# A change to a kernel

A Trainium2 kernel in raw Bass. Each change is traced through the code before it is run; then its result is given, and at the end why.

## The inputs

From the reference program:

~~~python
kernel_name = 'mk_vit_tower_d2_tok_img768_r4_bd6747'
~~~

The reference program's inputs, by name, type and shape:

~~~text
x: float32 [16, 3, 96, 96]
L0_tok_ln_gamma: float32 [3840]
L0_tok_ln_beta: float32 [3840]
L0_tok_W: float32 [192, 3840]
L0_tok_b: float32 [192]
L0_attn_Wqkv: float32 [576, 192]
L0_attn_Wproj: float32 [192, 192]
L0_attn_bproj: float32 [192]
L0_attn_s_q: float32 []
L0_attn_s_k: float32 []
L0_attn_s_v: float32 []
L0_attn_s_attn: float32 []
L0_attn_s_after: float32 []
L0_ffn_router_w: float32 [192, 8]
L0_ffn_router_b: float32 [8]
L0_ffn_w1: float32 [8, 192, 512]
L0_ffn_w2: float32 [8, 192, 512]
L0_ffn_w3: float32 [8, 512, 192]
L1_attn_ln1_w: float32 [192]
L1_attn_ln1_b: float32 [192]
L1_attn_ln2_w: float32 [192]
L1_attn_ln2_b: float32 [192]
L1_attn_in_proj_w: float32 [902, 192]
L1_attn_conv_w: float32 [512, 4]
L1_attn_conv_b: float32 [512]
L1_attn_dt_bias: float32 [6]
L1_attn_A_log: float32 [6]
L1_attn_D_skip: float32 [6]
L1_attn_ssm_norm_w: float32 [384]
L1_attn_out_proj_w: float32 [192, 384]
L1_attn_fc1_w: float32 [768, 192]
L1_attn_fc2_w: float32 [192, 384]
L1_ffn_router_w: float32 [8, 192]
L1_ffn_Wg: float32 [8, 768, 192]
L1_ffn_Wu: float32 [8, 768, 192]
L1_ffn_Wd: float32 [8, 192, 768]
~~~

## The kernel

This version passes the check below. Parts that the changes do not touch are left out, as marked.

~~~python
from contextlib import ExitStack
import numpy as np
import concourse.bass as bass
from concourse import mybir
ALU = mybir.AluOpType
ACT = mybir.ActivationFunctionType
F32 = mybir.dt.float32
BF16 = mybir.dt.bfloat16
I32 = mybir.dt.int32
U32 = mybir.dt.uint32
AX = mybir.AxisListType
P = 128
IMGS, CH, SIDE, PATCH = 16, 3, 96, 16
GRID = SIDE // PATCH
NTOK = GRID * GRID
T = IMGS * NTOK
TT = (T + P - 1) // P
TPAD = TT * P
LAST = T - (TT - 1) * P
D, DH, DM = 192, 96, 2
HB = IMGS // 2 * NTOK
WIN = GRID + 1
NWIN = IMGS * WIN * WIN
NCH = CH * 2 * 4
NALL = NCH + CH * 2
RING = 12
KTOK = PATCH * PATCH * CH * 5
PAIRS = IMGS // 2
HEADS, HD = 12, 16
HH = HEADS // 2
QLO, QHI, AHI = -4.0, 3.0, 7.0
MAGIC = 12582912.0
EPS = 1e-5
E = 8
SSH, SSD, SSN = 6, 64, 64
DI = SSH * SSD
DC = 4
HP = DI // P
SEG = NTOK + DC - 1
H = 64
M1_HALVES = (T + E * (H - 1)) // H
M1_TILES = M1_HALVES // 2
M2_TILES = (2 * T + E * (P - 1)) // P
M1_H, M2_H = 512, 768
REM = D - P
DW = 2 * P
M1_BUFS, M1_LOW, M2_BUFS = 12, 9, 6
W_LOADS, C_LOADS = 5, 2
AHEAD = 4
KEPT = 2
MAMBA_AT, ATTENTION_AT = 23 * 1024, 72 * 1024
WARM_ROWS = (3, 2)
AT_LAG, WARM_PAIR, WARM_LAST = 4, 2, 3
WARM_START, WARM_SCORES, WARM_SORTED, WARM_NORM = 8, 2, (9, 10), 14
WARM_SCAN, WARM_GATE = (6, 2, 3), 6
MIX_POOL = (1, 3, 5, 6, 7)
MIX_DVE = tuple(j for j in range(PAIRS) if j not in MIX_POOL)
OUT_BANK = (4, 2, 6, 7, 1)
WARM_FILL = (4, 2)
WARM_FIRST = (0, 4, 6, 6, 3)
WEFF = (3, 6, 9, 12)
TILE_BANK = (4, 5, 6, 7, 1)
KEPT_BANK = (4, 0, 6, 7, 1)
LG_BANK = (3, 4)
SUMS = 8
DX = D + 2
SUMS_AHEAD = 3
ORDER = (TT - 1,) + tuple(range(TT - 1))
N_CONST = 46
W2 = 2 * HH * NTOK
HG = HEADS // 4
OW = HG * NTOK
QE_ACT = 4
SEGW = SSH * NTOK
SPLITS = ((0, P, slice(REM, P)), (REM, D, slice(0, REM)))
Q_RUNS = ((0, 0, DH), (1, DH, 2 * DH), (0, 2 * DH, 3 * DH), (1, 3 * DH, 4 * DH))
V_RUNS = ((0, 2 * D, 3 * D),)
IN_RUNS = ((0, 0, 2 * P), (1, 2 * P, DI), (0, DI, DI + P), (1, DI + P, 2 * DI + P), (0, 2 * DI + P, 2 * DI + P + SSH))
FC_RUNS = ((0, 0, DI), (1, DI, 2 * DI))
RW_RUNS = ((0, 0, E),)
IN_PAIRS = ((DI, DI + P), (0, DI + 2 * P), (P, 2 * P))
def token_sums(eng, src, row, tot, step):
    w = src.rearrange("p y (r x) -> p (y r) x", x=WIN)
    step(eng.tensor_tensor(row[:].rearrange("p y r x -> p (y r) x"), w[:, :, 0:GRID], w[:, :, 1:WIN], ALU.add))
    r = row[:].rearrange("p y (b r) x -> p y b (r x)", r=WIN)
    t = tot[:, 0:T].rearrange("p (b n) -> p b n", n=NTOK)
    step(eng.tensor_tensor(t, r[:, 0, :, 0:NTOK], r[:, 0, :, GRID:GRID + NTOK], ALU.add))
    step(eng.tensor_tensor(t, t, r[:, 1, :, 0:NTOK], ALU.add))
    step(eng.tensor_tensor(t, t, r[:, 1, :, GRID:GRID + NTOK], ALU.add))
    for wy in range(2):
        for xh in range(2):
            half = slice(64 * xh, 64 * xh + 64)
            c = src[half, 1 - wy].rearrange("p (b r x) -> p b r x", r=WIN, x=WIN)
            c = c[:, :, wy:wy + GRID, 1 - xh:1 - xh + GRID]
            th = tot[half, 0:T].rearrange("p (b r x) -> p b r x", r=GRID, x=GRID)
            step(eng.tensor_tensor(th, th, c, ALU.add))
def build(nc, A, out):
    with ExitStack() as ctx:
        def sb(name, shape, dt=F32, scope=ctx):
            return scope.enter_context(nc.sbuf_tensor(name, shape, dt))
        ps = ctx.enter_context(nc.psum_tensor("ps", [P, 8, 512], F32))
        def row_of(b, n, parts=P):
            return ps[0:parts, b:b + n, :].rearrange("p b n -> p (b n)")
        def two_halves(b, parts=P):
            return ps[0:parts, b:b + 2, 0:HB]
        def scratch(name, rows, cols, dt):
            return nc.dram_tensor(name, (rows, cols), dt, kind="Internal").ap()
        token_x = [scratch("token_x0", TPAD, DW, F32), scratch("token_x1", TPAD, DW, F32)]
        token_y = [scratch("token_y0", TPAD + M1_TILES * P, D, BF16),
                   scratch("token_y1", 2 * TPAD + M2_TILES * P, D, F32)]
        ident = sb("ident", [P, P])
        identb = sb("identb", [P, P], BF16)
        ones = sb("ones", [P, P])
        onesb = sb("onesb", [P, P], BF16)
        earlier = sb("earlier", [P, P], BF16)
# ... lines 116 to 132 left out
        minus = sb("minus", [P, E - 1])
        busy = sb("busy", [P, 512], BF16)
        UP, DOWN = 3 * M1_H, M1_H // P * D
        early = sb("early", [P, UP + DOWN])
# ... lines 137 to 268 left out
        KEPT_AFTER = ((2, 3), (4, 9))
# ... lines 270 to 293 left out
        S = {n: ctx.enter_context(nc.semaphore(n)) for n in """
# ... lines 295 to 306 left out
        MOE = (dict(n=M1_TILES, hid=M1_H, k=1, w12=A["m1_w12"], w3=A["m1_w3"], before=0, bufs=M1_BUFS, slots=H),
# ... lines 308 to 312 left out
        GROUPS = [0, len(MOE[0]["groups"])]
        RESTS = [0, len(MOE[0]["groups"]) - 1]
        EARLY_PIECE = ("d_w0", "d_w1_wb10", "d_w2_wb11")
        ARRIVED = [f"d_wb{b}" for b in range(10)] + ["d_w1_wb10", "d_w2_wb11"]
        def weights_here(m, j):
            b, uses = weight_uses(m, j)
            if m == 0 and b >= E:
                return S[ARRIVED[b]], 16 * C_LOADS + (16 if b >= 10 else 0)
            return S[ARRIVED[b]], 16 * W_LOADS * uses
        def weight_uses(m, j):
            b = j % MOE[m]["bufs"]
            uses = j // MOE[m]["bufs"] + 1
            if m == 1:
                uses += len(range(b, M1_HALVES, M1_BUFS))
            return b, uses
        def rows_gathered(m, i):
            lo, hi = MOE[m]["groups"][i]
            rows = hi - lo
            if m == 1 and i < len(MOE[0]["groups"]):
                lo, hi = MOE[0]["groups"][i]
                rows += hi - lo
            return 16 * rows
        def scattered(m):
            return 8 * (M1_TILES - KEPT) if m == 1 else 0
        N_ATT, N_SSM, N_PROJ, N_FIRST = 16 * 25, 16 * 40, 16 * 8, 14
        def weighted_at(t):
            return 5 * TT + t + 1 + max(t - 2, 0)
        def final_at(t):
            return 5 * TT + (2 * t + 4 if t < TT - 2 else TT + t + 1)
        block = ctx.enter_context(nc.Block())
        @block.sync
        def _(sp):
            def load(dst, src, s):
                sp.dma_start(dst, src).then_inc(S[s], 16)
# ... lines 347 to 357 left out
            def rows_of(dst, name, lo, hi, cols, at, s):
                src = A[name]
                while lo < hi:
                    m, p = divmod(lo, DH)
                    n = min(hi - lo, DH - p)
                    load(dst[at:at + n, cols[0]:cols[1]], src[p:p + n, m, cols[2]:cols[3]], s)
                    lo, at = lo + n, at + n
            def split(dst, name, runs, s, shift=0):
                for v, c0, c1 in runs:
                    lo, hi, part = SPLITS[v]
                    cols = (c0 - shift, c1 - shift, c0, c1)
                    rows_of(dst[:, 0], name, lo, hi, cols, 0, s)
                    rows_of(dst[:, 1], name, (hi, 0)[v], (D, lo)[v], cols, part.start, s)
# ... lines 371 to 378 left out
            for dst, name in ((ln1, "ln1"), (ln2, "ln2")):
                for v in range(2):
                    lo, hi, _ = SPLITS[v]
                    at = 0
                    while lo < hi:
                        m, p = divmod(lo, DH)
                        n = min(hi - lo, DH - p)
                        sp.dma_start(dst[at:at + n, :, v], A[name][p:p + n, :, m],
                                     allow_slow_non_contiguous=True).then_inc(S["d_ssm"], 16)
                        lo, at = lo + n, at + n
            for dst, name in ((convw, "convw"), (convb, "convb"), (dskip, "dskip"), (dtb, "dtb"), (alog, "alog"),
# ... lines 390 to 412 left out
            def copied_weights(j, e):
                b, _ = weight_uses(0, j)
                up, down = wbuf[0][b]
                own = w1[:, bass.ds(e, 1), :].rearrange("p e n -> p (e n)")
                sp.dma_start(up, own[:, 0:UP]).then_inc(S[ARRIVED[b]], 16)
                sp.dma_start(down, own[:, UP:UP + DOWN].rearrange("p (c d) -> p c d", d=D)).then_inc(S[ARRIVED[b]], 16)
            def token_rows(m):
                sp.wait_ge(S["v_xn"], TT * (2 if m == 0 else 6))
                rows = token_x[m].rearrange("(t p) d -> p t d", p=P)
                load(rows[:, :, 0:D], xn[:], "d_tx")
                load(rows[:, :, D:DW], xn[:, :, P:D], "d_tx")
            def later_experts(m, first):
                r = MOE[m]
                for j in range(first, M1_HALVES if m == 0 else r["n"]):
# ... lines 427 to 431 left out
                    if j < E:
                        expert_weights(m, j)
                        continue
                    if m == 0 and j == E:
                        for i in range(E):
                            sp.wait_ge(*weights_here(0, i))
                    if m == 0 and j == M1_BUFS:
                        for i in range(E, M1_BUFS):
                            sp.wait_ge(*weights_here(0, i))
                    e = sp.value_load(te[0:1, j - E:j - E + 1], min_val=0, max_val=E - 1)
                    if m == 0 and j < M1_BUFS:
                        copied_weights(j, e)
                    else:
                        expert_weights(m, j, e)
            def results(m):
                r = MOE[m]
                for b in range(2):
                    sp.wait_ge(d_y[b], 8 * (r["n"] - KEPT) + scattered(m))
                for k in range(r["k"]):
                    y = token_y[m][k * TPAD:(k + 1) * TPAD, :].rearrange("(t p) d -> p t d", p=P)
                    s = ("d_yg", "d_yg2")[k]
                    load(yg[m][:, k, 0:TT - 1, :], y[:, 0:TT - 1], s)
                    load(yg[m][0:LAST, k, TT - 1, :], y[0:LAST, TT - 1], s)
            sp.wait_ge(S["p_ht"], TT)
            zeros = (busy[:, 0:D], busy[:].bitcast(F32)[:, 0:D])
            for m in range(2):
                for k in range(MOE[m]["k"]):
# ... lines 459 to 488 left out
        def _(pool):
            g = nc.gpsimd
            made = [0]
            def const(ins):
                made[0] += 1
                ins.then_inc(S["g_const"], 1)
                pool.wait_ge(S["g_const"], made[0])
# ... lines 496 to 505 left out
            for xh in range(2):
                twice = weff[64 * xh:64 * xh + 64].rearrange("p (c k) d -> p c k d", k=8)
                const(g.memset(twice[:, :, 3 - xh:6 - xh:2, D:D + 1], 2.0))
            const(g.memset(busy[:], 0.0))
            const(g.affine_select(out=ident[:], in_=ones[:], compare_op=ALU.is_equal, fill=0.0, base=0,
                                  pattern=[[-1, P]], channel_multiplier=1))
# ... lines 512 to 517 left out
            def step(ins):
                n_sq[0] += 1
                ins.then_inc(S["g_sq"], 1)
                pool.wait_ge(S["g_sq"], n_sq[0])
# ... lines 522 to 553 left out
            const(g.iota(iota_e[:], pattern=[[1, E]], base=0, channel_multiplier=0,
                         allow_small_or_imprecise_dtypes=True))
            const(g.iota(iota_t[:], pattern=[[1, M2_TILES - E], [-1, E - 1]], base=E - 2, channel_multiplier=0,
                         allow_small_or_imprecise_dtypes=True))
            def iota(out, pattern, base=0, channel_multiplier=0):
                const(g.iota(out, pattern=pattern, base=base, channel_multiplier=channel_multiplier,
                             allow_small_or_imprecise_dtypes=True))
            iota(neg_r[:], [[-1, P]])
            const(g.tensor_scalar(neg_r[:], neg_r[:], 1.0 / P, None, ALU.mult))
# ... lines 563 to 585 left out
                def gather(j):
                    g.indirect_dma_start(
                        xg[:, j, :], None, token_x[m],
                        bass.IndirectOffsetOnAxis(ap=src_id[:, j:j + 1], axis=0))\
                        .then_inc(S[f"d_xg{r['group_of'][j]}"], 16)
                def scatter(j):
                    pool.wait_ge(S["a_y"], j + 1 + before)
                    g.indirect_dma_start(
                        token_y[m], bass.IndirectOffsetOnAxis(ap=row_id[:, j:j + 1], axis=0),
                        ysb[m][:, j % 2, :], None).then_inc(d_y[j % 2], 16)
# ... lines 596 to 627 left out
        def _(act):
# ... lines 629 to 667 left out
            def deviation(i, t, twice=False):
                act.wait_ge(S["v_mv"], TT * (i - 1) + t + 1)
                a.activation(std[:, t:t + 1], mv[:, t, 1:2], ACT.Sqrt,
                             bias=eps2_t[:] if twice else eps_t[:], scale=1.0 + EPS if twice else 1.0)\
                    .then_inc(S["a_std"], 1)
            def deviations(i, twice=False):
                for t in range(TT):
                    deviation(i, t, twice)
            def transposed(i, padded=False, ln=None):
# ... lines 677 to 685 left out
                else:
                    act.wait_ge(S["d_ssm"], N_SSM)
                    a.activation(dst, src, ACT.Identity, bias=ln[:, 1, 0:1],
                                 scale=ln[:, 0, 0:1]).then_inc(S["a_xt"], 1)
            transposed(1, padded=True)
            act.wait_ge(S["v_cs"], 4)
            act.wait_ge(S["g_const"], N_CONST)
            def scaled(r):
                act.wait_ge(S["p_qk"], r + 1)
                a.activation(qf[:, r, :].rearrange("p (b n) -> p b n", b=2),
                             two_halves((4, 0)[r // 2] + 2 * (r % 2), DH), ACT.Identity,
                             bias=magic_t[0:DH, :], scale=rsc[0:DH, r // 2:r // 2 + 1]).then_inc(S["a_qf"], 1)
            def masked(hh):
                a.activation(qe[:, 1, :, hh, :], qi[:, 1, :].rearrange("p (b n) -> p b n", n=NTOK), ACT.Identity,
                             bias=mask_off[:, hh:hh + 1], scale=head_mask[:, hh:hh + 1]).then_inc(S["a_qe"], 1)
            def values(q):
                act.wait_ge(S["p_v"], q + 1)
                a.activation(vf[:, 4 * q:4 * q + 4].rearrange("p (b j) d -> p b (j d)", j=2),
                             ps[:, 4 + 2 * q:6 + 2 * q, 0:2 * D], ACT.Identity,
                             bias=magic_t[:], scale=rsc[:, 2:3]).then_inc(S["a_vf"], 1)
            def lower_values(q):
                act.wait_ge(S["v_vc"], q + 1)
                a.activation(vi[64:P, 4 * q:4 * q + 4, :, 1, :],
                             vc[64:P, 4 * q:4 * q + 4].rearrange("p j (h d) -> p j h d", d=HD), ACT.Identity,
                             bias=neg_magic[64:P, :]).then_inc(S["a_vi"], 1)
# ... lines 711 to 721 left out
            def rounded(q):
                act.wait_ge(S["p_av"], 2 * q + 2)
                a.activation(of[:, 2 * OW * q:2 * OW * (q + 1)], ps[:, 4 + q, 0:2 * OW],
                             ACT.Identity, bias=magic_t[:], scale=c_sc[:, 1:2]).then_inc(S["a_of"], 1)
# ... lines 726 to 741 left out
            def experts(m):
                r = MOE[m]
                n, half, before = r["n"], r["hid"] // 2, r["before"]
                def tokens_across(t):
                    act.wait_ge(S["p_rt"], TT * m + t + 1)
                    act.wait_ge(S["g_pad"], 2)
                    cols = P if t < TT - 1 else LAST
                    a.copy(xt[:, :, t * P:t * P + cols],
                           ps[:, 2 * (t % 2), 0:2 * P].rearrange("p (m c) -> p m c", m=DM)[:, :, 0:cols])\
                        .then_inc(S["a_rx"], 1)
# ... lines 752 to 760 left out
                def gathered(i):
                    lo, hi = r["groups"][i]
                    act.wait_ge(S["p_gt"], 2 * (GROUPS[m] + i) + 1)
                    a.copy(xgt_of[m][:, 0, lo * P:hi * P], ps[:, 6, 0:(hi - lo) * P]).then_inc(S["a_gt"], 1)
                def silu(j, s):
                    act.wait_ge(S["p_gu"], j * 2 + (s + 1 + 2 * before))
                    gates = ps[:, 2 * s, 0:half]
                    if m == 0:
                        gates = ps[:, 2 * (j % 2), s * half:s * half + half]
                        if j >= 1:
                            act.wait_ge(S["v_ht"], 2 * (j - 1) + s + 1)
                    a.activation(sg[:, s, 0:half], gates, ACT.Silu).then_inc(S["a_sg"], 1)
                def result(j):
                    act.wait_ge(S["p_y"], j + (1 + before))
                    if j >= 2:
                        act.wait_ge(d_y[j % 2], j // 2 * 16 + scattered(m))
                    a.copy(ysb[m][:, j % 2, :], ps[:, 4 + (j % 2 if m == 1 else 0), 0:D]).then_inc(S["a_y"], 1)
# ... lines 778 to 781 left out
                for j in range(n):
                    if j == 0:
                        silu(0, 0)
                        silu(0, 1)
                        gathered(1)
                    elif j % 2 == 1 and j + 1 < n:
                        gathered(j // 2 + 2)
                    elif m == 0 and j == n - 1:
                        act.wait_ge(S["p_oh"], 1)
                        a.copy(kept_at[0][:, 0], ps[:, 6, :].bitcast(BF16)[:, 0:T]).then_inc(S["a_oh"], 1)
# ... lines 792 to 869 left out
        def _(dve):
            v = nc.vector
            chain = [0]
            def link(ins):
                chain[0] += 1
                ins.then_inc(S["v_c"], 1)
                dve.wait_ge(S["v_c"], chain[0])
# ... lines 877 to 916 left out
            def moments(i, t):
                dve.wait_ge(S["p_ht"], i + 1)
                if i == 0:
                    dve.wait_ge(S["a_s1"], 1)
                link(v.tensor_scalar(negmu[:, t:t + 1], ps[:, TILE_BANK[t], D:D + 1], -1.0 / KTOK, None, ALU.mult))
                link(v.scalar_tensor_tensor(out=var[:, t:t + 1], in0=negmu[:, t:t + 1], scalar=negmu[:, t:t + 1],
                                            in1=mom[:, t:t + 1], op0=ALU.mult, op1=ALU.subtract))
                v.tensor_scalar(nvar[:, t:t + 1], var[:, t:t + 1], 0.0, None, ALU.min).then_inc(S["v_var"], 1)
# ... lines 925 to 940 left out
            def normalised_first(i, t):
                dve.wait_ge(S["a_std"], i + 1)
                v.reciprocal(rstd[:, t:t + 1], std[:, t:t + 1]).then_inc(S["v_rs"], 1)
                dve.wait_ge(S["v_rs"], i + 1)
                v.tensor_scalar(xn[:, t, :], h[:, t, :], mv[:, t, 0:1], rstd[:, t:t + 1],
                                ALU.subtract, ALU.mult).then_inc(S["v_xn"], 1)
            def statistics(i, t, src, between=None):
                v.bn_stats(st6[:, t, :], src[:, t, :]).then_inc(S["v_bn"], 1)
                if between is not None:
                    between()
                dve.wait_ge(S["v_bn"], TT * (i - 1) + t + 1)
                v.bn_aggr(mv[:, t, :], st6[:, t, :]).then_inc(S["v_mv"], 1)
            def layer_norm(i, tile, src, ready, base, stds, dst=xn, choose=None):
                n_r = TT * (i - 1)
                def reciprocal(t):
                    dve.wait_ge(S["a_std"], stds + t + 1)
                    v.reciprocal(rstd[:, t:t + 1], std[:, t:t + 1]).then_inc(S["v_rs"], 1)
                def normalised(t):
                    dve.wait_ge(S["v_rs"], n_r + t + 1)
                    v.tensor_scalar(dst[:, t, :], src[:, t, :], mv[:, t, 0:1], rstd[:, t:t + 1],
                                    ALU.subtract, ALU.mult).then_inc(S["v_xn"], 1)
                def between(t):
                    if t > 0:
                        normalised(t - 1)
                    if choose is not None and t >= 3:
                        choose[1](t - 3)
                for t in range(TT):
                    tile(t)
                    if t > 0:
                        reciprocal(t - 1)
                    if choose is not None and t >= 3:
                        choose[0](t - 3)
                    dve.wait_ge(S[ready], base + t + 1)
                    statistics(i, t, src, lambda: between(t))
                    if choose is not None and t >= 3:
                        choose[2](t - 3)
                reciprocal(TT - 1)
# ... lines 978 to 997 left out
            normalised_first(TT - 1, ORDER[-1])
            transposed(1, padded=True)
            v.reciprocal(rsc[:], scales[:]).then_inc(S["v_cs"], 1)
            link(v.tensor_tensor(c_sc[:, 2:3], scales[:, 0:1], scales[:, 1:2], ALU.mult))
# ... lines 1002 to 1009 left out
            def query(m):
                dve.wait_ge(S["a_qf"], m + 1)
                v.tensor_scalar(qi[:, m, :], qf[:, m, :], QHI + MAGIC, QLO + MAGIC, ALU.min, ALU.max)                    .then_inc(S["v_qc"], 1)
            def masked(m, hh):
                v.tensor_scalar(qe[:, m, :, hh, :], qi[:, m, :].rearrange("p (b n) -> p b n", n=NTOK),
                                MAGIC, head_mask[:, hh:hh + 1], ALU.subtract, ALU.mult).then_inc(S["v_qe"], 1)
            def values(q):
                j4 = slice(4 * q, 4 * q + 4)
                dve.wait_ge(S["a_vf"], q + 1)
                v.tensor_scalar(vc[:, j4], vf[:, j4], QHI + MAGIC, QLO + MAGIC, ALU.min, ALU.max)                    .then_inc(S["v_vc"], 1)
                dve.wait_ge(S["v_vc"], q + 1)
                v.tensor_scalar(vi[0:64, j4, :, 0, :], vc[0:64, j4].rearrange("p j (h d) -> p j h d", d=HD), MAGIC, None,
                                ALU.subtract).then_inc(S["v_vi"], 1)
# ... lines 1023 to 1040 left out
            def quantised(q):
                dve.wait_ge(S["a_of"], q + 1)
                cols, j2 = slice(2 * OW * q, 2 * OW * (q + 1)), slice(2 * NTOK * q, 2 * NTOK * (q + 1))
                link(v.tensor_scalar(oc[:, cols], of[:, cols], MAGIC, QLO, ALU.subtract, ALU.max))
                v.tensor_scalar(ot[:, :, j2].rearrange("p g (j n) -> p j g n", n=NTOK),
                                oc[:, cols].rearrange("p (j g n) -> p j g n", g=HG, n=NTOK), QHI, None, ALU.min)\
                    .then_inc(S["v_oi"], 1)
# ... lines 1048 to 1063 left out
            def attended(t):
                rows = P if t < TT - 1 else LAST
                dve.wait_ge(S["p_proj"], t + 1)
                v.scalar_tensor_tensor(out=h[0:rows, t, :], in0=ps[0:rows, TILE_BANK[t], 0:D],
                                       scalar=scales[0:rows, 4:5], in1=hb[0:rows, t, :],
                                       op0=ALU.mult, op1=ALU.add).then_inc(S["v_h"], 1)
            def experts(m, tile):
# ... lines 1071 to 1074 left out
                def logits(t):
                    if m == 1:
                        return ps[:, LG_BANK[t % 2], 0:E]
                    return logit[:, t, :]
                def read(t):
                    dve.wait_ge(S["p_lg"], TT * m + t + 1)
                    if m == 0:
                        v.tensor_tensor(logit[:, t, :], ps[:, LG_BANK[t % 2], 0:E], rb1[:], ALU.add)\
                            .then_inc(S["v_lr"], 1)
                def largest(t):
                    if m == 0:
                        dve.wait_ge(S["v_lr"], t + 1)
                    v.max(top8[:, t, :], logits(t)).then_inc(S["v_mx"], 1)
                def which(t):
                    dve.wait_ge(S["v_mx"], TT * m + t + 1)
                    v.max_index(idx8[:, t, :], top8[:, t, :], logits(t)).then_inc(S["v_ix"], 1)
# ... lines 1091 to 1110 left out
                def looked_up():
                    link(v.tensor_tensor(teb[:, 0:over, :], base_e[0:1, 1:E].unsqueeze(1).broadcast_to([1, over, E - 1]),
                                         iota_t[:, 0:over, :], ALU.is_le))
                    link(v.tensor_reduce(tef[:, 0:over], teb[:, 0:over, :], AX.X, ALU.add))
                    v.tensor_scalar(te[:, 0:over], tef[:, 0:over], float(E - 1), None, ALU.min)\
                        .then_inc(S["v_te"], 1)
# ... lines 1117 to 1134 left out
                def first_choice(t):
                    v.tensor_scalar(one_first[:, t, :], pos_r[:], slotf[:, 0, t:t + 1], None, ALU.is_equal)\
                        .then_inc(S["v_first"], 1)
# ... lines 1138 to 1147 left out
                link(v.scalar_tensor_tensor(out=slot_r[:, 0:K], in0=slot_m[:, 0:K], scalar=MAGIC,
                                            in1=slotf[:, 0:K], op0=ALU.subtract, op1=ALU.subtract))
                kt = K * TT
                link(v.tensor_tensor(at_n[:, 0:kt, 0:n], slot_m[:, 0:K].rearrange("p k t -> p (k t)").unsqueeze(2)
                                     .broadcast_to([P, kt, n]),
                                     tile_m[:, 0:n].unsqueeze(1).broadcast_to([P, kt, n]), ALU.is_equal))
                v.tensor_tensor(val_n[:, 0:kt, 0:K + 1, 0:n], at_n[:, 0:kt, 0:n].unsqueeze(2)
                                .broadcast_to([P, kt, K + 1, n]),
                                token_val[:, 0:K, :, 0:K + 1].rearrange("p k t c -> p (k t) c").unsqueeze(3)
                                .broadcast_to([P, kt, K + 1, n]), ALU.mult).then_inc(S["v_val"], 1)
                for i in range(kt):
                    v.tensor_scalar(at_r[:, i, :], neg_r[:], slot_r[:, i // TT, i % TT:i % TT + 1], None,
                                    ALU.is_equal).then_inc(S["v_inv"], 1)
# ... lines 1161 to 1175 left out
                def gathered(i):
                    lo, hi = r["groups"][i]
                    dve.wait_ge(S["p_gt"], 2 * (GROUPS[m] + i) + 2)
                    v.tensor_copy(xgt_of[m][:, 1, lo * P:hi * P], ps[:, 7, 0:(hi - lo) * P])\
                        .then_inc(S["v_gt"], 1)
                def product(j, s):
                    dve.wait_ge(S["a_sg"], j * 2 + (s + 1 + 2 * before))
                    ups = ps[:, 2 * s + 1, 0:half]
                    if m == 0:
                        ups = ps[:, 2 * (j % 2) + 1, s * half:s * half + half]
                    v.tensor_tensor(ht[:, j % 2, s, 0:half], sg[:, s, 0:half], ups, ALU.mult)\
                        .then_inc(S["v_ht"], 1)
# ... lines 1188 to 1203 left out
                def hidden_across(j):
                    dve.wait_ge(S["p_hx"], j + 1)
                    v.tensor_copy(hx, ps[:, 5, :].rearrange("p (s c n) -> p s c n", s=2, n=P))\
                        .then_inc(S["v_hx"], 1)
                for j in range(n):
                    if m == 0 and j >= 1:
                        hidden_across(j - 1)
                    if j == 0:
                        product(0, 0)
                        gathered(1)
                        product(0, 1)
                    elif j % 2 == 1 and j + 1 < n:
                        gathered(j // 2 + 2)
                    elif m == 0 and j == n - 1:
                        dve.wait_ge(S["p_oh"], 2)
                        v.tensor_copy(kept_at[0][:, 1], ps[:, 7, :].bitcast(BF16)[:, 0:T]).then_inc(S["v_oh2"], 1)
                    elif m == 1 and j >= n - KEPT:
                        l = j - n + KEPT
                        dve.wait_ge(S["p_oh"], 3 + l)
# ... lines 1223 to 1230 left out
            def routed(t):
                rows = P if t < TT - 1 else LAST
                dve.wait_ge(S["p_cmb"], t + 1)
                v.scalar_tensor_tensor(out=h[0:rows, t, :], in0=ps[0:rows, TILE_BANK[t], 0:D],
                                       scalar=gate[0:rows, 0, t:t + 1], in1=h[0:rows, t, :],
                                       op0=ALU.mult, op1=ALU.add).then_inc(S["v_h"], 1)
            experts(0, attended)
            layer_norm(3, routed, h, "v_h", 2 * TT, 2 * TT, dst=xn2)
            transposed(2, padded=True, ln=ln1)
            dve.wait_ge(S["a_std"], 3 * TT + 1)
            link(v.reciprocal(rstd2[:], std2[:]))
# ... lines 1242 to 1330 left out
            def scanned(t):
                dve.wait_ge(S["p_out"], t + 1)
                v.scalar_tensor_tensor(out=x2[:, t, :], in0=ps[:, OUT_BANK[t], 0:D],
                                       scalar=rstd2[:, t:t + 1], in1=xn[:, t, :], op0=ALU.mult, op1=ALU.add)\
                    .then_inc(S["v_x2"], 1)
# ... lines 1336 to 1348 left out
            def fed_forward(t):
                dve.wait_ge(S["p_f2"], t + 1)
                v.tensor_tensor(h[:, t, :], ps[:, TILE_BANK[t], 0:D], hb[:, t, :], ALU.add)\
                    .then_inc(S["v_h"], 1)
            experts(1, fed_forward)
            def weighted(k, t):
                rows = P if t < TT - 1 else LAST
                if k == 1:
                    dve.wait_ge(S["v_h"], 4 * TT + t + 1)
                v.scalar_tensor_tensor(out=h[0:rows, t, :], in0=yg[1][0:rows, k, t, :],
                                       scalar=gate[0:rows, k, t:t + 1], in1=h[0:rows, t, :],
                                       op0=ALU.mult, op1=ALU.add).then_inc(S["v_h"], 1)
            def kept_added(t):
                rows = P if t < TT - 1 else LAST
                dve.wait_ge(S["p_cmb"], TT + t + 1)
                dve.wait_ge(S["v_h"], weighted_at(t))
                v.tensor_tensor(h[0:rows, t, :], h[0:rows, t, :], ps[0:rows, KEPT_BANK[t], 0:D], ALU.add)\
                    .then_inc(S["v_h"], 1)
# ... lines 1367 to 1377 left out
        def _(pe):
            mm = nc.tensor.matmul
            def keep_busy(bank, n):
                for _ in range(n):
                    mm(ps[:, bank, :], busy[:, 0:P], busy[:], start=True, stop=True)
            pe.wait_ge(S["g_const"], N_FIRST)
            keep_busy(0, WARM_START)
            def chunk(n, t):
                return mm(ps[:, TILE_BANK[t], 0:D + 1], xp[:, n % RING, t * P:t * P + P], weff[:, n, 0:D + 1],
                          start=(n == 0), stop=(n == NCH - 1))
# ... lines 1388 to 1396 left out
            for i, t in enumerate(ORDER):
                for n in range(NCH - 8, NCH):
                    ins = chunk(n, t)
                    if (i, n) == (1, NCH - 5):
                        pe.wait_ge(S["d_att"], N_ATT)
                        mm(ps[:, 0, 0:D], ones[0:1, :], tok_b[:], start=True, stop=False)
                        pe.wait_ge(S["v_acc"], 7)
                        mm(ps[:, 0, 0:D], ones[:], acc[:, 0, :], start=False, stop=True).then_inc(S["p_st"], 1)
                ins.then_inc(S["p_ht"], 1)
                if i == 0:
                    pe.wait_ge(S["g_sq"], SUMS + 2)
                    for u in range(TT):
                        ins = mm(ps[:, 2, u:u + 1], tot[:, u * P:u * P + P], inv_k[:], start=True, stop=True)
                    ins.then_inc(S["p_st"], 1)
                    pe.wait_ge(S["a_s1"], 1)
                    mm(ps[:, 3, 0:D], ones[LAST:LAST + 1, :], s1row[LAST:LAST + 1, :], start=True, stop=True)\
                        .then_inc(S["p_st"], 1)
            def transposes(i, src, count, order=tuple(range(TT))):
                for at_, t in enumerate(order):
# ... lines 1416 to 1421 left out
                    if order[0] == 0:
                        keep_busy(TILE_BANK[t % 4], 2)
                    elif t != order[0]:
                        keep_busy(TILE_BANK[order[1]], WARM_FIRST[at_])
                pe.wait_ge(S["a_xt"], i)
                pe.wait_ge(S["v_xt"], i)
            def windows(m, b, rows=slice(0, P)):
                return xtp[rows, m, :, b, 0:NTOK]
            def paired(outs, w, cols, moving):
                for v in range(2):
                    c0, c1 = cols[v]
                    for b in range(2):
                        mm(outs[v][b], w[:, 0, c0:c1], moving(v, b), start=True, stop=False)
                for b in range(2):
                    done = []
                    for v in range(2):
                        c0, c1 = cols[v]
                        rows = SPLITS[v][2]
                        done.append(mm(outs[v][b], w[rows, 1, c0:c1], moving(1 - v, b, rows), start=False, stop=True))
                return done
            transposes(1, xn, 0, ORDER)
# ... lines 1443 to 1448 left out
            def both(m, j, rows=slice(0, P)):
                return xtp[rows, m, j].rearrange("p i n -> p (i n)")
# ... lines 1451 to 1463 left out
            def scores(j):
                if j == 0:
                    pe.wait_ge(S["a_qf"], 4)
                    keep_busy(3, WARM_SCORES)
                    pe.wait_ge(S["v_qe"], 2 * HH - QE_ACT)
                    pe.wait_ge(S["a_qe"], QE_ACT)
# ... lines 1470 to 1472 left out
                for i in range(2):
                    for m in range(DM):
                        ins = mm(ps[64 * i:64 * i + 64, j % 3, m * HH * NTOK:(m + 1) * HH * NTOK],
                                 ki[:, m, PAIRS * i + j, :],
                                 qe[:, m, PAIRS * i + j].rearrange("p h n -> p (h n)"), start=True, stop=True)
                ins.then_inc(S["p_sc"], 1)
            def attend(j):
# ... lines 1480 to 1483 left out
                for g in range(HG):
                    for c in range(4):
                        hh, at_ = HG * c + g, j % 2 * OW + g * NTOK
                        ins = mm(ps[32 * c:32 * c + 32, 4 + j // 2, at_:at_ + NTOK],
                                 vi[:, j, hh].rearrange("p i d -> p (i d)"),
                                 at[:, j % 2, hh * NTOK:(hh + 1) * NTOK],
                                 start=True, stop=True, tile_position=(0, 32 * c))
                ins.then_inc(S["p_av"], 1)
            for j in range(PAIRS + AT_LAG):
                if j >= AT_LAG:
                    attend(j - AT_LAG)
                    keep_busy(3, WARM_PAIR if j < PAIRS else WARM_LAST)
                if j < PAIRS:
                    scores(j)
                    if j in (1, 2):
                        keep_busy(3, WARM_FILL[j - 1])
            PARTS = (((0, 0, P, 0),), ((0, P, P, 0),), ((0, 2 * P, 32, 0), (1, 0, 32, 32), (1, 32, 64, 64)),
                     ((1, 96, P, 0),), ((1, 96 + P, LAST, 0),))
            pe.wait_ge(S["d_proj"], N_PROJ)
            def attention_out(t):
                pe.wait_ge(S["v_oi"], 2 if t == 0 else 4)
                for g in range(HG):
                    for i, c0, n, r0 in PARTS[t]:
                        ins = mm(ps[r0:r0 + n, TILE_BANK[t], 0:D], ot[:, g, c0:c0 + n], wproj[:, i, g, :],
                                 start=(g == 0), stop=(g == HG - 1))
                ins.then_inc(S["p_proj"], 1)
            def feed_forward_out(t, rs):
                if rs[-1] == HP - 1:
                    pe.wait_ge(S["v_fc"], HP if t < 2 else HP + 1)
                for r in rs:
                    ins = mm(ps[:, TILE_BANK[t], 0:D], ft[:, r, t * P:t * P + P], fc2[:, r, :],
                             start=(r == 0), stop=(r == HP - 1))
                if rs[-1] == HP - 1:
                    ins.then_inc(S["p_f2"], 1)
            def experts(m_, summand):
                r = MOE[m_]
                n, hid, before = r["n"], r["hid"], r["before"]
                tiles = hid // P // 2
                def tokens_across(t):
                    pe.wait_ge(S["v_xn"], TT * (5 * m_ if m_ else 1) + t + 1)
                    if t >= 2:
                        pe.wait_ge(S["a_rx"], TT * m_ + t - 1)
                    for m in range(DM):
                        ins = nc.tensor.transpose(ps[:, 2 * (t % 2), m * P:m * P + P],
                                                  xn[:, t, REM * m:REM * m + P], ident[:])
                    ins.then_inc(S["p_rt"], 1)
                    keep_busy(TILE_BANK[t], 2 if t < TT - 1 else 1)
                def logits(t):
                    pe.wait_ge(S["a_rx"], TT * m_ + t + 1)
                    if t >= 2:
                        pe.wait_ge(S["v_lr" if m_ == 0 else "v_ix"], TT * m_ + t - 1)
                    for m in range(DM):
                        ins = mm(ps[:, LG_BANK[t % 2], 0:E], xt[:, m, t * P:t * P + P], rw[m_][:, m, :],
                                 start=(m == 0), stop=(m == 1))
                    ins.then_inc(S["p_lg"], 1)
                pe.wait_ge(S["g_const"], N_CONST)
                for t in range(SUMS_AHEAD):
                    summand(t)
                for t in range(TT + 1):
                    if t < TT:
                        tokens_across(t)
                    if t >= 1:
                        logits(t - 1)
                        keep_busy(TILE_BANK[min(t, TT - 1)], 2)
                    if t + SUMS_AHEAD < TT:
                        summand(t + SUMS_AHEAD)
                pe.wait_ge(S["v_oh"], m_ + 1)
                for t in range(TT):
                    for u in range(t):
                        mm(ps[:, 7, t * E:t * E + E], onesb[:], ohb[:, u, :], start=(u == 0), stop=False)
                    mm(ps[:, 7, t * E:t * E + E], earlier[:], ohb[:, t, :], start=(t == 0), stop=True)
                for t in range(TT):
                    k = P if t < TT - 1 else LAST
                    ins = mm(ps[:, 7, TT * E:TT * E + E], onesb[0:k, :], ohb[0:k, t, :], start=(t == 0),
                             stop=(t == TT - 1))
                ins.then_inc(S["p_rk"], 1)
                def first_tile():
                    for t in range(TT):
                        k = P if t < TT - 1 else LAST
                        pe.wait_ge(S["v_first"], t + 1 if m_ == 0 else TT + min(2 * t + 3, 2 * TT))
                        for m in range(2):
                            ins = mm(ps[:, 6 + m, 0:P], xn[0:k, t, REM * m:REM * m + P], one_first[0:k, t, :], start=(t == 0), stop=(t == TT - 1))
                    ins.then_inc(S["p_gt"], 2)
                def sources():
                    kt, o = r["k"] * TT, r["k"] * n
                    pe.wait_ge(S["v_val"], m_ + 1)
                    for i in range(kt):
                        k = P if i % TT < TT - 1 else LAST
                        pe.wait_ge(S["v_inv"], TT * m_ + i + 1)
                        v0, v1 = val_n[0:k, i, 0, 0:n], val_n[0:k, i, 1, 0:n]
                        if m_ == 1:
                            v0 = v0.unsqueeze(1).broadcast_to([k, 2, n])
                            v1 = val_n[0:k, i, 1:3, 0:n]
                        mm(ps[:, 5, 0:o], at_r[0:k, i, :], v0, start=(i == 0), stop=False)
                        mm(ps[:, 5, 0:o], at_r[0:k, i, :], v1, start=False, stop=False)
                        ins = mm(ps[:, 5, o:o + n], at_r[0:k, i, :], at_n[0:k, i, 0:n], start=False,
                                 stop=(i == kt - 1))
                    ins.then_inc(S["p_inv"], 1)
                def gathered(i):
                    lo, hi = r["groups"][i]
                    pe.wait_ge(S[f"d_xg{i}"], rows_gathered(m_, i))
                    pe.wait_ge(S["a_gt"], GROUPS[m_] + i)
                    if i == 1:
                        pe.wait_ge(S["a_f1"], 2 * m_ + 2)
                    else:
                        pe.wait_ge(S["v_gt"], RESTS[m_] + i - 1)
                    for m in range(2):
                        for c in range(hi - lo):
                            ins = nc.tensor.transpose(ps[:, 6 + m, c * P:c * P + P],
                                                      xg[:, lo + c, m * P:m * P + P], ident[:])
                        ins.then_inc(S["p_gt"], 1)
                keep_busy(0, WARM_SORTED[m_])
                first_tile()
                sources()
                def up_main(j, s):
                    up, _ = wbuf[m_][j % r["bufs"]]
                    if s == 0:
                        pe.wait_ge(*weights_here(m_, j))
                        pe.wait_ge(S["a_gt"], GROUPS[m_] + r["group_of"][j] + 1)
                        if j == 0:
                            pe.wait_ge(S["a_f1"], 2 * m_ + 2)
                        else:
                            pe.wait_ge(S["v_gt"], RESTS[m_] + r["group_of"][j])
                    if j >= 1:
                        pe.wait_ge(S["v_ht"], 2 * (j - 1 + before) + s + 1)
                    for g in range(2):
                        for c in range(tiles):
                            col = g * hid + (s * tiles + c) * P
                            mm(ps[:, 2 * s + g, c * P:c * P + P], up[:, col:col + P],
                               xgt[:, 0, j * P:j * P + P], start=(c == 0), stop=False)
                def up_rest(j, s):
                    up, _ = wbuf[m_][j % r["bufs"]]
                    for c in range(tiles):
                        col = 2 * hid + (s * tiles + c) * P
                        for g in range(2):
                            rows = slice(REM * g, REM * g + REM)
                            ins = mm(ps[:, 2 * s + g, c * P:c * P + P], up[rows, col:col + P],
                                     xgt[rows, 1, j * P:j * P + P], start=False, stop=(c == tiles - 1))
                    ins.then_inc(S["p_gu"], 1)
                def down(j):
                    _, dn = wbuf[m_][j % r["bufs"]]
                    pe.wait_ge(S["v_ht"], 2 * (j + before) + 2)
                    if j == 1:
                        pe.wait_ge(S["v_id"], m_ + 1)
                    if j >= 2:
                        pe.wait_ge(S["a_y"], j + (before - 1))
                    for c in range(2 * tiles):
                        ins = mm(ps[:, 4 + j % 2, 0:D], ht[:, j % 2, c // tiles, c % tiles * P:c % tiles * P + P],
                                 dn[:, c, :], start=(c == 0), stop=(c == 2 * tiles - 1))
                    ins.then_inc(S["p_y"], 1)
                def kept_across(l):
                    pe.wait_ge(S["v_ol"], KEPT * m_ + l + 1)
                    pe.wait_ge(S["a_gt"], GROUPS[m_] + len(r["groups"]))
                    pe.wait_ge(S["v_gt"], RESTS[m_] + len(r["groups"]) - 1)
                    if m_ == 1 and l >= 1:
                        pe.wait_ge(S["a_oh"], 1 + l)
                        pe.wait_ge(S["v_oh2"], 1 + l)
# ... lines 1641 to 1649 left out
                def combine():
# ... lines 1651 to 1664 left out
                    for t in range(TT):
                        k = P if t < TT - 1 else LAST
                        o = ps[0:k, TILE_BANK[t], 0:D]
                        mm(o, identb[0:k, 0:k], yg[0][0:k, 0, t, :], start=True, stop=False)
                        for l in range(KEPT):
                            ins = mm(o, kept_at[0][:, l, t * P:t * P + k], ysb[0][:, (n - KEPT + l) % 2, :],
                                     start=False, stop=(l == KEPT - 1))
                        ins.then_inc(S["p_cmb"], 1)
                def up_pair(j):
# ... lines 1674 to 1680 left out
                    for g in range(2):
                        for i in range(2):
                            at = j * P + H * i
                            mm(ps[H * i:H * i + H, 2 * (j % 2) + g, :], xgt_of[0][:, 0, at:at + H],
                               wbuf[0][(2 * j + i) % M1_BUFS][0][:, g * hid:(g + 1) * hid], start=True, stop=False)
                def up_pair_rest(j):
                    if j == 0:
                        pe.wait_ge(S["a_f1"], 2)
                    for i in range(2):
                        for g in range(2):
                            at, rows = j * P + H * i, slice(REM * g, REM * g + REM)
                            ins = mm(ps[H * i:H * i + H, 2 * (j % 2) + g, :], xgt_of[0][rows, 1, at:at + H],
                                     wbuf[0][(2 * j + i) % M1_BUFS][0][rows, 2 * hid:3 * hid], start=False, stop=True)
                    ins.then_inc(S["p_gu"], 2)
                def hidden_across(j):
                    pe.wait_ge(S["v_ht"], 2 * j + 2)
                    if j == 0:
                        pe.wait_ge(S["v_id"], 1)
                    else:
                        pe.wait_ge(S["v_hx"], j)
                    for c in range(hid // P):
                        ins = nc.tensor.transpose(ps[:, 5, c * P:c * P + P],
                                                  ht[:, j % 2, c // 2, c % 2 * P:c % 2 * P + P], ident[:])
                    ins.then_inc(S["p_hx"], 1)
                def down_pair(j):
                    pe.wait_ge(S["v_hx"], j + 1)
                    if j >= 1:
                        pe.wait_ge(S["a_y"], j)
                    for c in range(hid // P):
                        for i in range(2):
                            ins = mm(ps[H * i:H * i + H, 4, 0:D], hx[:, c // 2, c % 2, H * i:H * i + H],
                                     wbuf[0][(2 * j + i) % M1_BUFS][1][:, c, :],
                                     start=(c == 0), stop=(c == hid // P - 1))
                    ins.then_inc(S["p_y"], 1)
                if m_ == 0:
                    for j in range(n):
                        up_pair(j)
                        if j == 0:
                            up_pair_rest(0)
                            keep_busy(2, WARM_ROWS[0])
                            gathered(1)
                            keep_busy(2, WARM_ROWS[1])
                            continue
                        hidden_across(j - 1)
                        if j % 2 == 1 and j + 1 < n:
                            gathered(j // 2 + 2)
                        elif j == n - 1:
# ... lines 1728 to 1735 left out
                for j in range(n):
                    up_main(j, 0)
                    up_main(j, 1)
                    if j % 2 == 1 and j + 1 < n:
                        gathered(j // 2 + 2)
                    elif m_ == 0 and j == n - 1:
                        for l in range(KEPT):
                            kept_across(l)
                    elif m_ == 1 and j >= n - KEPT:
                        kept_across(j - n + KEPT)
                    up_rest(j, 0)
                    up_rest(j, 1)
                    if j == 0:
                        gathered(1)
                        pe.wait_ge(S["v_id"], m_ + 1)
                        keep_busy(5, 3)
                    else:
                        down(j - 1)
# ... lines 1754 to 1756 left out
            pe.wait_ge(S["v_h"], 2 * TT + 1)
            keep_busy(0, WARM_NORM)
            transposes(2, xn2, 2 * TT)
            dt_cols, bc_cols = slice(2 * DI + P, 2 * DI + P + SSH), slice(2 * DI, 2 * DI + P)
            for b in range(2):
                mm(ps[64 * b:64 * b + SSH, 6, 0:HB], inproj[:, 0, dt_cols], windows(0, b), start=True, stop=False)
            for b in range(2):
                ins = mm(ps[64 * b:64 * b + SSH, 6, 0:HB], inproj[REM:P, 1, dt_cols], windows(1, b, slice(REM, P)),
                         start=False, stop=True)
            ins.then_inc(S["p_dt"], 1)
            for b in range(2):
                mm(ps[:, b, 0:HB], inproj[:, 0, bc_cols], windows(1, b), start=True, stop=False)
            pe.wait_ge(S["a_dtr"], 2)
            for j in range(PAIRS):
# ... lines 1771 to 1775 left out
            for b in range(2):
                ins = mm(ps[:, b, 0:HB], inproj[0:REM, 1, bc_cols], windows(0, b, slice(0, REM)),
                         start=False, stop=True)
            ins.then_inc(S["p_in"], 1)
            pe.wait_ge(S["v_u"], 3)
# ... lines 1781 to 1795 left out
            for b in range(IMGS):
                i = b % 2
                ins = mm(ps[64 * i:64 * i + 64, 7, (b // 2) * NTOK:(b // 2 + 1) * NTOK], bt[:, b, :],
                         ct[:, b, 0:NTOK], start=True, stop=True)
            ins.then_inc(S["p_g"], 1)
            pe.wait_ge(S["v_av"], 1)
            pe.wait_ge(S["a_z"], 2)
            for j in range(PAIRS):
                ins = mm(ps[:, j // 2, (j % 2) * SEGW:(j % 2 + 1) * SEGW], later_blk[:],
                         av[:, j].rearrange("p h n -> p (h n)"), start=True, stop=True)
                if j % 2 == 1:
                    ins.then_inc(S["p_seg"], 1)
            pe.wait_ge(S["a_z"], 3)
            keep_busy(4, WARM_SCAN[0])
            pe.wait_ge(S["a_xs"], 5)
            pe.wait_ge(S["g_dg"], HP)
            def skip(r):
                if r < 2:
                    pe.wait_ge(S["a_dec"], 2 * r + 2)
                mm(ps[:, 2 * r + 1, 0:HB], dg[:, r, :], xst[:, r, 8:IMGS, 0:NTOK], start=True, stop=False)
            def token_major(j):
                if j == 1:
                    pe.wait_ge(S["v_gm"], 1)
                if j >= 2:
                    pe.wait_ge(S["v_dtx"], j - 1)
                for r in range(HP):
                    ins = nc.tensor.transpose(ps[:, 6 + j % 2, r * P:r * P + P],
                                              xst[:, r, 2 * j:2 * j + 2, :].rearrange("p i n -> p (i n)"),
                                              ident[:])
                ins.then_inc(S["p_xs"], 1)
# ... lines 1826 to 1840 left out
            for j in range(PAIRS + 2):
# ... lines 1842 to 1847 left out
                if j < 2:
                    keep_busy(4, WARM_SCAN[1 + j])
            def squares(b, ts):
                for r in range(HP):
                    pe.wait_ge(S["a_ysq"], HP * b + r + 1)
                    for t in ts:
                        ins = mm(ps[:, 0, t:t + 1], ysq[:, r, t * P:t * P + P], ones[:, 0:1],
                                 start=(r == 0 and t == 0), stop=(r == HP - 1 and t == TT - 1))
                return ins
            def projected(t):
                for r in range(HP):
                    ins = mm(ps[:, OUT_BANK[t], 0:D], yt[:, r, t * P:t * P + P], outproj[:, r, :],
                             start=(r == 0), stop=(r == HP - 1))
                ins.then_inc(S["p_out"], 1)
            squares(0, (0, 1))
            keep_busy(6, WARM_GATE)
            pe.wait_ge(S["g_ssm"], 6)
            squares(1, (2, 3, 4)).then_inc(S["p_ssq"], 1)
# ... lines 1866 to 1871 left out
            def halves(m, b, rows=slice(0, P)):
                return xt[rows, m, HB * b:HB * b + HB]
# ... lines 1874 to 1883 left out
def _halves(w):
    return w.reshape(DM, DH, -1).transpose(1, 0, 2)
def _chunks(w):
    return w.reshape(-1, P, w.shape[-1]).transpose(1, 0, 2)
def _patch_rows(w):
    n = w.shape[0]
    w = w.reshape(n, 2, 8, 2, 8, 5, CH)
    sh = np.stack([w[..., s, :] for s in (1, 3, 4, 2)])
    sh = sh.transpose(4, 3, 5, 6, 2, 0, 1)
    sh = sh.reshape(P, NCH, n)
    un = w[..., 0, :]
    un = un[:, ::-1, :, ::-1]
    un = un.transpose(3, 2, 4, 5, 1, 0).reshape(P, CH * 2, n)
    return sh, un
def _rows(w):
    return np.broadcast_to(w.reshape(1, -1), (P, w.size))
def kernel(**inputs):
# ... lines 1901 to 1924 left out
    L = "L1_attn_"
# ... lines 1926 to 1939 left out
    for name, arr in a.items():
        arrays["in_" + name] = np.ascontiguousarray(arr)
        aps[name] = nc.dram_tensor("in_" + name, arr.shape, mybir.dt.from_np(arr.dtype),
                                   kind="ExternalInput").ap()
    out = nc.dram_tensor("out_h", (T, D), F32, kind="ExternalOutput").ap()
# ... lines 1945 to 1948 left out
~~~

## The check

Each version is built for the chip and then run in the instruction-level simulator with its race detector on. The run must end, and the outputs must be finite and agree with the reference within bounds. A version can fail by a data race, a semaphore race, a deadlock, NaN or inf, wrong values, a read of memory that it has not written, or a refusal by the build. The simulator fills memory that was never written with NaN and refuses most reads of bytes that still belong to an earlier tile.

## Change 1, to the kernel above

~~~diff
--- before.py
+++ after.py
@@ -51,7 +51,7 @@
 MAMBA_AT, ATTENTION_AT = 23 * 1024, 72 * 1024
 WARM_ROWS = (3, 2)
 AT_LAG, WARM_PAIR, WARM_LAST = 4, 2, 3
-WARM_START, WARM_SCORES, WARM_SORTED, WARM_NORM = 8, 2, (9, 10), 14
+WARM_START, WARM_SCORES, WARM_SORTED, WARM_NORM = 8, 2, (9, 12), 14
 WARM_SCAN, WARM_GATE = (6, 2, 3), 6
 MIX_POOL = (1, 3, 5, 6, 7)
 MIX_DVE = tuple(j for j in range(PAIRS) if j not in MIX_POOL)
@@ -65,6 +65,7 @@
 SUMS = 8
 DX = D + 2
 SUMS_AHEAD = 3
+WARM_LIST = 3
 ORDER = (TT - 1,) + tuple(range(TT - 1))
 N_CONST = 46
 W2 = 2 * HH * NTOK
@@ -1547,6 +1548,8 @@
                         keep_busy(TILE_BANK[min(t, TT - 1)], 2)
                     if t + SUMS_AHEAD < TT:
                         summand(t + SUMS_AHEAD)
+                if m_ == 1:
+                    keep_busy(0, WARM_LIST)
                 pe.wait_ge(S["v_oh"], m_ + 1)
                 for t in range(TT):
                     for u in range(t):
@@ -1566,6 +1569,8 @@
                     ins.then_inc(S["p_gt"], 2)
                 def sources():
                     kt, o = r["k"] * TT, r["k"] * n
+                    if m_ == 1:
+                        keep_busy(0, WARM_LIST)
                     pe.wait_ge(S["v_val"], m_ + 1)
                     for i in range(kt):
                         k = P if i % TT < TT - 1 else LAST
@@ -1578,6 +1583,8 @@
                         mm(ps[:, 5, 0:o], at_r[0:k, i, :], v1, start=False, stop=False)
                         ins = mm(ps[:, 5, o:o + n], at_r[0:k, i, :], at_n[0:k, i, 0:n], start=False,
                                  stop=(i == kt - 1))
+                        if m_ == 1 and i < kt - 1:
+                            mm(ps[:, 0, 0:P], busy[:, 0:P], busy[:, 0:P], start=True, stop=True)
                     ins.then_inc(S["p_inv"], 1)
                 def gathered(i):
                     lo, hi = r["groups"][i]
~~~

### Trace

1. The hunks in order.
 - `WARM_SORTED` goes from (9, 10) to (9, 12): the second expert layer's `keep_busy(0, ...)` before `first_tile()` issues 12 matmuls instead of 10, into PSUM bank 0, reading `busy`.
 - `WARM_LIST = 3` is a new module constant.
 - In `experts` on the PE queue, after the token loop, `m_ == 1` adds `keep_busy(0, 3)` ahead of the wait on `v_oh`.
 - In `sources()`, `m_ == 1` adds `keep_busy(0, 3)` ahead of the wait on `v_val`.
 - In the loop of `sources()`, `m_ == 1 and i < kt - 1` adds one matmul of `busy[:, 0:P]` by `busy[:, 0:P]` into `ps[:, 0, 0:P]`.

2. Sizes. T = 16·36 = 576, TT = 5, LAST = 64, M2_TILES = (1152 + 8·127)//128 = 16. For m_ = 1, `kt` = 2·5 = 10 and `o` = 2·16 = 32. So the loop adds 9 matmuls, at i = 0..8, and none at i = 9.

3. Operands. `busy` is `sb("busy", [P, 512], BF16)`, in the outermost scope, so its slot is never handed on. `const(g.memset(busy[:], 0.0))` writes it, and PE waits for `g_const` at `N_FIRST` before its first use, then at `N_CONST` in `experts`. The visible other use, `zeros = (busy[:, 0:D], ...)`, is a source. Stationary [128,128] and moving [128,128] in bf16, with an fp32 output of 128 columns, or 512 in `keep_busy`, fit one 2 KiB bank. The names `mm`, `busy` and `WARM_LIST` are in scope where used.

4. Does the first new `keep_busy(0, 3)` overwrite bank 0 before a reader is done? `tokens_across(t)` puts transposes in bank `2 * (t % 2)`: t = 0, 2, 4 in bank 0, t = 1, 3 in bank 2. The reader is the ACT `a.copy(xt..., ps[:, 2 * (t % 2), 0:2 * P]...)` with `a_rx`. For t = 0, `tokens_across(2)` waits `a_rx` ≥ 5 + 1, and t = 4 waits for 8, which covers t = 2. At trip t = 5 the loop runs `logits(4)`, which waits `a_rx` ≥ 5 + 5 = 10. The new call stands after that trip in the same queue, so the copy of t = 4 has completed. The wait in `logits` closes it.

5. Does some other result live in bank 0 here? `feed_forward_out` uses `TILE_BANK` = 4, 5, 6, 7, 1; logits use banks 3 and 4; ranks use bank 7; `first_tile` uses banks 6 and 7; sources use bank 5. Bank 0 was already overwritten by `tokens_across(4)`, so only its transposes could have mattered, and step 4 settles those. `KEPT_BANK` holds a 0, but that belongs to the combine at the end of the layer. The lines of `combine` and `kept_across` are partly left out; they run after `up_main` has reused the bank.

6. Do the extra matmuls with `start=True` disturb the open accumulation in bank 5? At i = 0 the group opens with `start=(i == 0)`; columns 32:48 rely on that cleared bit state, with `start=False`. The extra one writes bank 0. The Trainium skill's PSUM page says a first-matmul flag clears the bits of the 2 KiB bank it writes, and only that bank. Bank 5 at i = 1, a middle i = 5 and i = 9 therefore accumulates as before.

7. Is the increment on `p_inv` moved? The added `mm` does not assign to `ins`. At i = 9 `ins` is the bank-5 matmul into `o:o + n`, with `stop=True`, and no extra follows it. One increment, on the same instruction; the TensorE page has matmuls complete in program order, so it still covers the whole list.

8. Can the later fillers meet a reader of bank 0? Between step 4's call and `up_main(0, 0)`, no printed ACT or DVE instruction reads bank 0: `silu(0, 0)` for m = 1 waits `p_gu`, raised by `up_rest` afterwards. `up_main(0, 0)` opens bank 0 with `start=(c == 0)`, so the zeros are discarded, and it follows on the same queue.

9. Could the fillers block progress? They carry no wait and raise no semaphore. The two standing in front of `v_oh` and `v_val` only delay PE; the producers on DVE await PE increments issued earlier, such as `p_lg` and `p_rk`, which precede them in the queue. No cycle arises, and no SBUF or PSUM is added.

10. Weighing up: the riskiest access is the first filler into bank 0 after the transpose of t = 4, and `pe.wait_ge(S["a_rx"], TT * m_ + t + 1)` in `logits(4)` closes it. Every other addition is a dead write into the same bank, on one queue. The forecast is that the version passes.

Verdict before the run: it passes the check (chance of passing: 96 in 100).

### Result

The version passed the check. It also gave the right result on a Trainium2 chip.

## Why change 1 passed

A near version failed with a data race:

~~~text
PsumBankConflict: PSUM bank conflict (core 0): PE WRITE(ps) and the earlier DVE READ(ps) both use PSUM bank 4, partitions 0-31, and nothing orders them: the earlier instruction is DVE instruction #375 and engine PE is only synchronized with DVE instructions through #374.
Prior Instruction I-2446 : DVE MaxIndex wait:S[v_mx]>=9 out=[dt.uint32@idx8_set+24:[[40, 128], [1, 8]]] in=[dt.float32@top8_set+24:[[40, 128], [1, 8]], dt.float32@ps_set+2048:[[4096, 128], [1, 8]]]  update:S[v_ix]++1
[cut]
~~~

From that version to this one:

~~~diff
--- before.py
+++ after.py
@@ -1550,5 +1550,5 @@
                         summand(t + SUMS_AHEAD)
                 if m_ == 1:
-                    keep_busy(4, WARM_LIST)
+                    keep_busy(0, WARM_LIST)
                 pe.wait_ge(S["v_oh"], m_ + 1)
                 for t in range(TT):
@@ -1571,5 +1571,5 @@
                     kt, o = r["k"] * TT, r["k"] * n
                     if m_ == 1:
-                        keep_busy(4, WARM_LIST)
+                        keep_busy(0, WARM_LIST)
                     pe.wait_ge(S["v_val"], m_ + 1)
                     for i in range(kt):
@@ -1585,5 +1585,5 @@
                                  stop=(i == kt - 1))
                         if m_ == 1 and i < kt - 1:
-                            mm(ps[:, 4, 0:P], busy[:, 0:P], busy[:, 0:P], start=True, stop=True)
+                            mm(ps[:, 0, 0:P], busy[:, 0:P], busy[:, 0:P], start=True, stop=True)
                     ins.then_inc(S["p_inv"], 1)
                 def gathered(i):
~~~

Bank 0 could most easily have broken at the first added `keep_busy(0, WARM_LIST)`, ahead of the wait on `v_oh`. The last earlier users of bank 0 are the transposes of `tokens_across(4)` and the ACT `a.copy` that reads them and raises `a_rx`. `logits(4)` runs in the last trip of the token loop, before the filler, and waits `a_rx` ≥ 5 + 4 + 1 = 10. That wait orders the copy before the filler. The later fillers meet no printed reader of bank 0.

The near version put the fillers in bank 4, which is `LG_BANK[1]`. The message names the `MaxIndex` waiting `v_mx` ≥ 9, with an input at `ps_set+2048`. That is `which(3)`: 5 + 3 + 1 = 9, and 4·512 = 2048. The newest wait on `v_ix` is the one in `logits(4)`, ≥ 5 + 4 − 1 = 8, which covers `which(2)` only, so a write to bank 4 there is unordered with the read by `which(3)`. The message does not name the writing line; it is likely the first filler, since the other two come after the wait on `v_oh`.

The deciding rule is the skill page's bank × quadrant rule on PSUM collisions, and the message applies it. Bank 0 has no such late DVE reader. The version also ran right on the chip.

The trace in hindsight. The forecast was right, and step 4 decided it: the `a_rx` ≥ 10 wait covers the copy of t = 4. Step 9 has one false clause: it says `p_lg` and `p_rk` "precede them in the queue", but `p_rk` is raised after the filler in front of `v_oh`; it precedes only those in `sources()`. The conclusion stands, because DVE raises `v_oh` ahead of its own wait on `p_rk`, so PE's wait on `v_oh` does not depend on `p_rk`. Steps 5 and 8 rest partly on left-out lines of `combine`, `kept_across` and `experts`; the pass settles those doubts for the simulator. The counts 16, 10, 32 and 9 recount correctly.

To carry over. When a filler matmul is added on PE, take the bank it writes, find that bank's last reader on ACT or DVE, and check that a wait already passed on PE reaches that reader's count rather than an earlier one's.
